# A change to a kernel

A Trainium2 kernel in raw Bass. Each change is traced through the code before it is run; then its result is given, and at the end why.

## The inputs

From the reference program:

~~~python
kernel_name = 'mk_adaln_d1_jaxref_r8_967b26'
~~~

The reference program's inputs, by name, type and shape:

~~~text
L0_attn_x: float32 [1, 2048, 128]
L0_attn_w_qkv: float32 [384, 128]
L0_attn_w_gated: float32 [128, 128]
L0_attn_w_proj: float32 [128, 128]
L0_attn_gn_weight: float32 [128]
L0_attn_gn_bias: float32 [128]
L0_ffn_weight_q: int8 [128, 128]
L0_ffn_weight_scale: float32 [128]
L0_ffn_bias: float32 [128]
L0_c: float32 [1, 128]
L0_wmod: float32 [128, 768]
~~~

## The kernel

This version passes the check below. Parts that the changes do not touch are left out, as marked.

~~~python
from contextlib import ExitStack
import numpy as np
import concourse.bass as bass
from concourse import mybir
F32 = mybir.dt.float32
BF16 = mybir.dt.bfloat16
I32 = mybir.dt.int32
ALU = mybir.AluOpType
ACT = mybir.ActivationFunctionType
AX = mybir.AxisListType
P = 128
T = 2048
C = 128
H, D = 16, 8
L = 32
NJ = P // L
NG = H // NJ
TILES = T // P
GT = 2
GROUPS = TILES // GT
GW = GT * P
NC = GW // L
EARLY = 4
SLOTS = NC + 1
LN_EPS = 1e-5
Q_EPS = 1e-6
Q_MAX = 127.0
ROUND = 12582912.0
WIDTHS = dict(ident=P, ropec=TILES * 2 * D, ropes=TILES * 2 * D, mask=P, qdec=L, vdec=H, jmask=NJ, kmask=L,
# ... lines 30 to 34 left out
CONSTS = _n
def constants():
# ... lines 37 to 43 left out
    def table(first, second):
        return np.concatenate([first, second], axis=1)
# ... lines 46 to 54 left out
    c = {
# ... lines 56 to 58 left out
        "mask": mask.reshape(P, P),
        "qdec": gamma[head_of][:, None] ** pos[None, :],
        "vdec": gamma[None, :] ** (L - p % L)[:, None],
        "jmask": (head_of % NJ)[:, None] == np.arange(NJ)[None, :],
        "kmask": ((head_of % NJ)[:, None] == (pos // D)[None, :]) * D ** -0.5,
        "decay": np.where(np.arange(SLOTS)[None, :] == 0, 0.0, gamma[head_of][:, None] ** float(L)),
        "heads": (head_of[:, None] == head_of[None, :]) / -float(D),
    }
    return np.concatenate([np.asarray(c[k], np.float32) for k in WIDTHS], axis=1)
def build(nc, x, wqkv, wgate, wproj, gnw, gnb, wq8, wscale, fbias, cvec, wmod, consts, out):
    with ExitStack() as ctx:
        def sb(name, shape, dt=F32):
            return ctx.enter_context(nc.sbuf_tensor(name, shape, dt))
        def sem(name):
            return ctx.enter_context(nc.semaphore(name))
        X = sb("X", [P, TILES, C])
        K = sb("K", [P, CONSTS])
# ... lines 76 to 96 left out
        gscale = sb("gscale", [P, C])
        gbias = sb("gbias", [P, C])
        wf0 = sb("wf0", [C, C])
        wf = sb("wf", [C, C])
# ... lines 101 to 107 left out
        XN = sb("XN", [P, 2, GT, C])
        HT = sb("HT", [C, GROUPS, GW])
        SG = sb("SG", [C, T])
        T1 = sb("T1", [P, 2, 2 * C])
        T2 = sb("T2", [P, 2, 2 * C])
        QK = sb("QK", [P, 2, GT, 2 * C])
        VD = sb("VD", [P, 2, GT, C])
        QG = sb("QG", [C, 2, NG, GW])
        KX = sb("KX", [C, 2, NC, NJ, L])
        VX = sb("VX", [P, 2, NC, NG, L])
        VB = sb("VB", [P, 2, GT, NJ, C])
        AM = sb("AM", [P, 3, NJ * P])
        KV = sb("KV", [C, 2, L, SLOTS])
        SC = sb("SC", [C, 2, L, SLOTS])
        DEC = sb("DEC", [C, L, SLOTS])
        Y = sb("Y", [C, T])
        SGY = sb("SGY", [C, T])
        gst = sb("gst", [C, GROUPS, 6])
        gmv = sb("gmv", [C, 2])
        ghead = sb("ghead", [C, 2])
        nmw = sb("nmw", [C, 1])
        WpW = sb("WpW", [C, C])
        WpB = sb("WpB", [C, C])
        WpN = sb("WpN", [C, C])
        WA = sb("WA", [C, C])
        WB = sb("WB", [C, C])
        gsq = sb("gsq", [C, 1])
        gve = sb("gve", [C, 1])
        grs = sb("grs", [C, 1])
        X2 = sb("X2", [P, 4, GT, C])
        XB = sb("XB", [P, 6, GT, C])
        st2 = sb("st2", [P, TILES, 6])
        mv2 = sb("mv2", [P, TILES, 2])
        ve2 = sb("ve2", [P, TILES])
        rs2 = sb("rs2", [P, TILES])
        nb2 = sb("nb2", [P, TILES])
        Z = sb("Z", [P, 2, GT, C])
        ZC = sb("ZC", [P, 2, GT, C])
        H2 = sb("H2", [P, 3, GT, C])
        am = sb("am", [P, TILES])
        xs = sb("xs", [P, TILES])
        rx = sb("rx", [P, TILES])
        U = sb("U", [P, 2, GT, C])
        rbias = sb("rbias", [P, 2])
        XQ = sb("XQ", [C, 2, GW], BF16)
        OUT = sb("OUT", [P, 4, GT, C])
        def bank(name):
            return ctx.enter_context(nc.psum_tensor(name, [P, 512], F32))
        pH = bank("pH")
        pQ = [bank("pQ0"), bank("pQ1")]
        pR = bank("pR")
        pK = bank("pK")
        pA = [bank("pA0"), bank("pA1")]
        pY = bank("pY")
        pP = [pA[0], pA[1], pY, pH]
        pU = [pR, pK]
        pF = [pQ[0], pQ[1]]
        pT = [pA[0], pA[1]]
        pL = [pY, pH]
        x_loaded = [sem(f"x_loaded{g}") for g in range(GROUPS)]
        consts_loaded = sem("consts_loaded")
        ident_loaded = sem("ident_loaded")
        mod_loaded = sem("mod_loaded")
        mod_rows_loaded = sem("mod_rows_loaded")
        weights_loaded = sem("weights_loaded")
        out_weights_loaded = sem("out_weights_loaded")
        dve_set = sem("dve_set")
        qg_zeroed, vb_zeroed, vx_zeroed = sem("qg_zeroed"), sem("vb_zeroed"), sem("vx_zeroed")
        silu_ready, silu_rows = sem("silu_ready"), sem("silu_rows")
        mod_psum, mcol_ready, mrow_ready = sem("mod_psum"), sem("mcol_ready"), sem("mrow_ready")
        mod_step = sem("mod_step")
        gates_ready = sem("gates_ready")
        ln1_stats, ln1_mv, ln1_ve, ln1_rstd = sem("ln1_stats"), sem("ln1_mv"), sem("ln1_ve"), sem("ln1_rstd")
        xn_ready, ht_psum, ht_ready = sem("xn_ready"), sem("ht_psum"), sem("ht_ready")
        qkv_psum, qkv_read = sem("qkv_psum"), sem("qkv_read")
        g_psum, g_ready = sem("g_psum"), sem("g_ready")
        rope_parts, qk_ready, vd_ready = sem("rope_parts"), sem("qk_ready"), sem("vd_ready")
        qt_psum, kt_psum, kx_ready = sem("qt_psum"), sem("kt_psum"), sem("kx_ready")
        qg_first, qg_ready = sem("qg_first"), sem("qg_ready")
        warm_zeroed = sem("warm_zeroed")
        vb_loaded = [sem("vb_loaded0"), sem("vb_loaded1")]
        vx_ready = sem("vx_ready")
        kv_psum, kv_ready, states_ready = sem("kv_psum"), sem("kv_ready"), sem("states_ready")
        a_psum, a_ready, y_partial = sem("a_psum"), sem("a_ready"), sem("y_partial")
        y_psum, y_ready, gn_stats = sem("y_psum"), sem("y_ready"), sem("gn_stats")
        gn_step, gn_psum, gn_ve, gn_rstd = sem("gn_step"), sem("gn_psum"), sem("gn_ve"), sem("gn_rstd")
        gate_ready, prep_step, gated_y = sem("gate_ready"), sem("prep_step"), sem("gated_y")
        wa_ready, wb_ready = sem("wa_ready"), sem("wb_ready")
        proj_psum, x2_ready = sem("proj_psum"), sem("x2_ready")
        xb_ready = sem("xb_ready")
        ln2_stats, ln2_mv, ln2_ve, ln2_rstd = sem("ln2_stats"), sem("ln2_mv"), sem("ln2_ve"), sem("ln2_rstd")
        nb2_ready = sem("nb2_ready")
        z_ready, zc_ready, h2_ready = sem("z_ready"), sem("zc_ready"), sem("h2_ready")
        amax_ready, xs_ready, rx_ready = sem("amax_ready"), sem("xs_ready"), sem("rx_ready")
        u_ready, u_psum, xq_ready = sem("u_ready"), sem("u_psum"), sem("xq_ready")
# ... lines 203 to 209 left out
        def _(sp):
            def load_x(g):
                sp.dma_start(X[:, GT * g:GT * g + GT, :], x_tiles[:, GT * g:GT * g + GT, :]).then_inc(x_loaded[g], 16)
            load_x(0)
            sp.dma_start(Cc[:], cvec).then_inc(mod_loaded, 16)
            sp.dma_start(Wmod[:, 0:2 * C], wmod[:, 0:2 * C]).then_inc(mod_loaded, 16)
            sp.dma_start(K[:, 0:P], consts[:, 0:P]).then_inc(ident_loaded, 16)
            sp.dma_start(Wqkv[:], wqkv).then_inc(weights_loaded, 16)
            load_x(1)
            sp.dma_start(K[:, P:CONSTS], consts[:, P:CONSTS]).then_inc(consts_loaded, 16)
            sp.dma_start(Wg[:], wgate).then_inc(weights_loaded, 16)
            load_x(2)
            sp.dma_start(Wmod[:, 2 * C:6 * C], wmod[:, 2 * C:6 * C]).then_inc(mod_rows_loaded, 16)
            for g in range(3, GROUPS):
                load_x(g)
            sp.dma_start(Wp[:], wproj).then_inc(out_weights_loaded, 16)
            sp.dma_start(W8[:], wq8).then_inc(out_weights_loaded, 16)
            sp.dma_start(Gn[:, 0:1], gnw).then_inc(out_weights_loaded, 16)
            sp.dma_start(Gn[:, 1:2], gnb).then_inc(out_weights_loaded, 16)
            sp.dma_start(Frow[:, 0, :], wscale.partition_broadcast(P)).then_inc(out_weights_loaded, 16)
            sp.dma_start(Frow[:, 1, :], fbias.partition_broadcast(P)).then_inc(out_weights_loaded, 16)
            def spread_v(g):
                b = g % 2
                sp.wait_ge(vd_ready, GT * (g + 1))
                if g >= 2:
                    sp.wait_ge(kv_psum, g - 1)
                for m in range(NJ):
                    rows = slice(L * m, L * m + L)
                    sp.dma_start(VB[rows, b, :, m, :], VD[rows, b, :, :]).then_inc(vb_loaded[b], 16)
            sp.wait_ge(vb_zeroed, 1)
            for g in range(GROUPS):
                spread_v(g)
            for g in range(GROUPS - 1):
                sp.wait_ge(out_ready, GT * (g + 1))
                sp.dma_start(out_tiles[:, GT * g:GT * g + GT, :], OUT[:, g % 4, :, :]).then_inc(out_stored[g % 4], 16)
            for i in range(GT):
                n = GT * (GROUPS - 1) + i
                sp.wait_ge(out_ready, n + 1)
                sp.dma_start(out_tiles[:, n, :], OUT[:, (GROUPS - 1) % 4, i, :]).then_inc(last_stored, 16)
            for b in range(4):
                sp.wait_ge(out_stored[b], 16 * ((GROUPS - 2 - b) // 4 + 1))
            sp.wait_ge(last_stored, 16 * GT)
        @block.gpsimd
        def _(pool):
# ... lines 254 to 257 left out
            def ln1_root(g):
                t = slice(GT * g, GT * g + GT)
                pool.wait_ge(ln1_mv, GT * (g + 1))
                pool.tensor_scalar(ve1[:, t], mv1[:, t, 1], LN_EPS, None, ALU.add).then_inc(ln1_ve, 1)
                pool.wait_ge(ln1_ve, g + 1)
                pool.tensor_tensor(rs1[:, t], ve1[:, t], expo[:], ALU.pow).then_inc(ln1_rstd, 1)
            def ln2_root(g):
                t = slice(GT * g, GT * g + GT)
                pool.wait_ge(ln2_ve, g + 1)
                pool.tensor_tensor(rs2[:, t], ve2[:, t], expo[:], ALU.pow).then_inc(ln2_rstd, 1)
            def add_rotations(g):
                for i in range(GT):
                    n = GT * g + i
                    pool.wait_ge(rope_parts, 2 * (n + 1))
                    if g >= 2:
                        pool.wait_ge(kv_psum, g - 1)
                    pool.tensor_tensor(QK[:, g % 2, i, :], T1[:, n % 2, :], T2[:, n % 2, :], ALU.add)\
                        .then_inc(qk_ready, 1)
            def gate_y(g):
                pool.wait_ge(y_ready, g + 1)
                pool.wait_ge(g_ready, g + 1)
                t = slice(GW * g, GW * g + GW)
                pool.tensor_tensor(SGY[:, t], Y[:, t], SG[:, t], ALU.mult).then_inc(gated_y, 1)
            def gated_weights():
                pool.wait_ge(gate_ready, 2)
                pool.tensor_tensor(gscale[:], Frow[:, 0, :], gate[:, 1, :], ALU.mult).then_inc(prep_step, 1)
                pool.tensor_tensor(WpG[:], Wp[:], gate[:, 0, :], ALU.mult).then_inc(prep_step, 1)
                pool.tensor_tensor(gbias[:], Frow[:, 1, :], gate[:, 1, :], ALU.mult).then_inc(gates_ready, 1)
                pool.wait_ge(prep_step, 1)
                pool.tensor_tensor(wf[:], wf0[:], gscale[:], ALU.mult).then_inc(prep_step, 1)
            def normed_weights():
                pool.wait_ge(prep_step, 2)
                pool.tensor_scalar(WpW[:], WpG[:], Gn[:, 0:1], None, ALU.mult).then_inc(gates_ready, 1)
                pool.tensor_scalar(WpB[:], WpG[:], Gn[:, 1:2], None, ALU.mult).then_inc(gates_ready, 1)
            def split_weights(k):
                part, rest, after = [(0, wf, wf1), (1, wf1, wf2), (2, wf2, None)][k]
                pool.wait_ge(prep_step, 3 + 2 * k)
                ins = pool.tensor_copy(wpart[:, part, :], rest[:])
                if after is None:
                    ins.then_inc(gates_ready, 1)
                else:
                    ins.then_inc(prep_step, 1)
                    pool.wait_ge(prep_step, 4 + 2 * k)
                    pool.tensor_tensor(after[:], rest[:], wpart[:, part, :], ALU.subtract).then_inc(prep_step, 1)
            pool.memset(QG[:, 0], 0.0)
            ln1_root(0)
            ln1_root(1)
            pool.memset(QG[:, 1], 0.0).then_inc(qg_zeroed, 1)
            add_rotations(0)
            ln1_root(2)
# ... lines 308 to 311 left out
                    gate_y(g - 1)
                if g + 2 < GROUPS:
                    add_rotations(g + 2)
                if g + 4 < GROUPS:
                    ln1_root(g + 4)
                if g == 3:
                    gated_weights()
                if g == 4:
                    normed_weights()
                if g in (5, 6, 7):
                    split_weights(g - 5)
            pool.wait_ge(gn_ve, 1)
            pool.tensor_tensor(grs[:], gve[:], expo[:, 0:1], ALU.pow).then_inc(gn_rstd, 1)
            for g in range(EARLY, GROUPS):
                gate_y(g)
            def add_bias(g):
                if g >= 6:
                    pool.wait_ge(out_ready, GT * (g - 5))
                pool.tensor_tensor(XB[:, g % 6], X2[:, g % 4], gbias[:, None, :].to_broadcast([P, GT, C]),
                                   ALU.add).then_inc(xb_ready, 1)
            def add_shift(g):
                pool.wait_ge(zc_ready, g + 1)
                if g >= 3:
                    pool.wait_ge(u_ready, GT * (g - 2))
                pool.tensor_tensor(H2[:, g % 3], ZC[:, g % 2], mrow[:, 1:2, :].to_broadcast([P, GT, C]), ALU.add)\
                    .then_inc(h2_ready, 1)
            for g in range(GROUPS + 1):
                if 2 <= g:
                    add_shift(g - 2)
                if g < GROUPS:
                    ln2_root(g)
                if g >= 1:
                    add_bias(g - 1)
            add_shift(GROUPS - 1)
        @block.scalar
        def _(act):
            act.wait_ge(mod_loaded, 32)
            act.activation(silu_c[:], Cc[:], ACT.Silu).then_inc(silu_ready, 1)
            def norm_in(g):
                act.wait_ge(mcol_ready, 2)
                act.wait_ge(ht_psum, g + 1)
                act.activation(HT[:, g, :], pH[:, 0:GW], ACT.Identity, bias=mcol[:, 0:1], scale=mcol[:, 1:2])\
                    .then_inc(ht_ready, 1)
            def gate_in(g):
                act.wait_ge(g_psum, g + 1)
                act.activation(SG[:, GW * g:GW * g + GW], pH[:, GW:2 * GW], ACT.Silu).then_inc(g_ready, 1)
            def late_gates_in(k):
                act.wait_ge(g_psum, EARLY + 2 * (k + 1))
                t = GW * (EARLY + 2 * k)
                act.activation(SG[:, t:t + 2 * GW], pQ[k][:], ACT.Silu).then_inc(g_ready, 2)
            def spread_k(g):
                act.wait_ge(consts_loaded, 16)
                act.wait_ge(kt_psum, g + 1)
                if g >= 2:
                    act.wait_ge(a_psum, GT * (g - 1))
                for j in range(NJ):
                    act.activation(KX[:, g % 2, :, j, :], pK[:, 0:GW].rearrange("p (n t) -> p n t", t=L), ACT.Copy,
                                   scale=const["jmask"][:, j:j + 1])\
                        .then_inc(kx_ready, 1)
            def spread_v(g, chunks=range(NJ)):
                b = g % 2
                act.wait_ge(vx_zeroed, 1)
                act.wait_ge(vd_ready, GT * (g + 1))
                if g >= 2:
                    act.wait_ge(y_psum, g - 1)
                src = VD[:, b].rearrange("p i (q c) -> p i q c", q=NG)
                for m in chunks:
                    for j in range(NJ):
                        act.copy(VX[L * j:L * j + L, b, m::NJ, :, D * j:D * j + D],
                                 src[L * m:L * m + L, :, :, D * j:D * j + D]).then_inc(vx_ready, 1)
            def spread_q(g):
                act.wait_ge(qg_zeroed, 1)
                act.wait_ge(qt_psum, g + 1)
                if g >= 2:
                    act.wait_ge(y_psum, g - 1)
                for q in range(NG):
                    rows = slice(L * q, L * q + L)
                    act.copy(QG[rows, g % 2, q, :], pR[rows, 0:GW]).then_inc(qg_ready, 1)
            norm_in(0)
            norm_in(1)
            spread_v(0, range(NJ // 2))
            spread_k(0)
            gate_in(0)
            spread_v(0, range(NJ // 2, NJ))
            gate_in(1)
            spread_q(1)
            norm_in(2)
            spread_k(1)
            spread_v(1)
            gate_in(2)
            norm_in(3)
            for g in range(1, GROUPS):
                if g + 1 < GROUPS:
                    spread_q(g + 1)
                    spread_k(g + 1)
                    spread_v(g + 1)
                if g + 2 < EARLY:
                    gate_in(g + 2)
                if g + 3 < GROUPS:
                    norm_in(g + 3)
            def keep_x2(g):
                act.wait_ge(proj_psum, g + 1)
                if g >= 4:
                    act.wait_ge(xb_ready, g - 3)
                    act.wait_ge(zc_ready, g - 3)
                act.copy(X2[:, g % 4], pP[g % 4][:, 0:GW].rearrange("p (i c) -> p i c", i=GT)).then_inc(x2_ready, 1)
            def normed_x(g):
                act.wait_ge(nb2_ready, g + 1)
                if g >= 2:
                    act.wait_ge(zc_ready, g - 1)
                for i in range(GT):
                    n = GT * g + i
                    act.activation(Z[:, g % 2, i, :], X2[:, g % 4, i, :], ACT.Identity, bias=nb2[:, n:n + 1],
                                   scale=rs2[:, n:n + 1]).then_inc(z_ready, 1)
            def quantize(g):
                b = g % 2
                act.wait_ge(rx_ready, g + 1)
                if g >= 2:
                    act.wait_ge(u_psum, g - 1)
                for i in range(GT):
                    n = GT * g + i
                    act.activation(U[:, b, i, :], H2[:, g % 3, i, :], ACT.Identity, bias=rbias[:, 0:1],
                                   scale=rx[:, n:n + 1]).then_inc(u_ready, 1)
            def unbias_tile(i):
                act.wait_ge(u_psum, GROUPS - 1 + i + 1)
                act.activation(XQ[:, (GROUPS - 1) % 2, P * i:P * i + P], pT[i][:, 0:P], ACT.Identity,
                               bias=rbias[:, 1:2]).then_inc(xq_ready, 1)
            def unbias(g):
                b = g % 2
                act.wait_ge(u_psum, g + 1)
                if g >= 2:
                    act.wait_ge(ffn_psum, g - 1)
                act.activation(XQ[:, b, :], pU[b][:, 0:GW], ACT.Identity, bias=rbias[:, 1:2]).then_inc(xq_ready, 1)
            late_gates_in(0)
            act.wait_ge(gates_ready, 2)
            act.wait_ge(gn_rstd, 1)
            act.activation(WA[:], WpW[:], ACT.Copy, scale=grs[:]).then_inc(wa_ready, 1)
            late_gates_in(1)
            keep_x2(0)
            keep_x2(1)
            for g in range(1, GROUPS):
                if g >= 3:
                    quantize(g - 3)
                normed_x(g - 1)
                if g + 1 < GROUPS:
                    keep_x2(g + 1)
                if g >= 3:
                    unbias(g - 3)
            normed_x(GROUPS - 1)
            quantize(GROUPS - 3)
            quantize(GROUPS - 2)
            unbias(GROUPS - 3)
            quantize(GROUPS - 1)
            unbias(GROUPS - 2)
            for i in range(GT):
                unbias_tile(i)
        @block.vector
        def _(dve):
            def ln1(g):
                dve.wait_ge(x_loaded[g], 16)
                for i in range(GT):
                    n = GT * g + i
                    dve.bn_stats(st1[:, n, :], X[:, n, :]).then_inc(ln1_stats, 1)
                for i in range(GT):
                    n = GT * g + i
                    dve.wait_ge(ln1_stats, n + 1)
                    dve.bn_aggr(mv1[:, n, :], st1[:, n, :]).then_inc(ln1_mv, 1)
            def ln1_apply(g):
                dve.wait_ge(ln1_rstd, g + 1)
                if g >= 2:
                    dve.wait_ge(ht_psum, g - 1)
                for i in range(GT):
                    n = GT * g + i
                    dve.tensor_scalar(XN[:, g % 2, i, :], X[:, n, :], mv1[:, n, 0:1], rs1[:, n:n + 1],
                                      ALU.subtract, ALU.mult).then_inc(xn_ready, 1)
            ropec = const["ropec"].rearrange("p (n a d) -> p n a d", n=TILES, a=2)
            ropes = const["ropes"].rearrange("p (n a r i) -> p n a r i", n=TILES, a=2, r=2)
            def rope(g, i):
# ... lines 490 to 492 left out
                ps = pQ[n % 2]
                dve.wait_ge(qkv_psum, n + 1)
                if n >= 2:
                    dve.wait_ge(qk_ready, n - 1)
                dve.tensor_tensor(T1[:, n % 2, :].rearrange("p (a h d) -> p a h d", a=2, h=H),
                                  ps[:, 0:2 * C].rearrange("p (a h d) -> p a h d", a=2, h=H),
                                  ropec[:, n, :, None, :].to_broadcast([P, 2, H, D]), ALU.mult)\
                    .then_inc(rope_parts, 1)
                for a in range(2):
                    src = ps[:, C * a:C * a + C].rearrange("p (h r i) -> p h r i", h=H, r=2)
                    ins = dve.tensor_tensor(
                        T2[:, n % 2, C * a:C * a + C].rearrange("p (h r i) -> p h r i", h=H, r=2),
                        src[:, :, ::-1, :], ropes[:, n, a, None, :, :].to_broadcast([P, H, 2, D // 2]), ALU.mult)
                ins.then_inc(rope_parts, 1)
            def decay_v(g, i):
                b, n = g % 2, GT * g + i
                ps = pQ[n % 2]
                if i == 0 and g >= 2:
                    dve.wait_ge(vb_loaded[b], 16 * NJ * (g // 2))
                    dve.wait_ge(vx_ready, NJ * NJ * (g - 1))
                dve.tensor_tensor(VD[:, b, i, :].rearrange("p (h d) -> p h d", h=H),
                                  ps[:, 2 * C:3 * C].rearrange("p (h d) -> p h d", h=H),
                                  const["vdec"][:, :, None].to_broadcast([P, H, D]), ALU.mult)\
                    .then_inc(vd_ready, 1)
            def decay_y(g):
                dve.wait_ge(y_psum, g + 1)
                dve.tensor_tensor(Y[:, GW * g:GW * g + GW].rearrange("p (n t) -> p n t", t=L),
                                  pY[:, 0:GW].rearrange("p (n t) -> p n t", t=L),
                                  const["qdec"][:, None, :].to_broadcast([C, NC, L]), ALU.mult).then_inc(y_ready, 1)
            def states(g):
                b = g % 2
# ... lines 524 to 527 left out
                else:
                    dve.wait_ge(states_ready, g)
                    dve.tensor_copy(KV[:, b, :, 0], SC[:, 1 - b, :, NC]).then_inc(kv_ready, 1)
                dve.wait_ge(kv_psum, g + 1)
                dve.tensor_tensor(KV[:, b, :, 1:SLOTS].rearrange("p e n -> p n e"),
                                  pR[:, GW:2 * GW].rearrange("p (n e) -> p n e", e=L),
                                  const["kmask"][:, None, :].to_broadcast([C, NC, L]), ALU.mult).then_inc(kv_ready, 1)
                dve.wait_ge(kv_ready, 2 * (g + 1))
                dve.tensor_tensor_scan(SC[:, b].rearrange("p e n -> p (e n)"), DEC[:].rearrange("p e n -> p (e n)"),
                                       KV[:, b].rearrange("p e n -> p (e n)"), 0.0, ALU.mult, ALU.add)\
                    .then_inc(states_ready, 1)
            def mask_scores(n):
                dve.wait_ge(a_psum, n + 1)
                if n >= 3:
                    dve.wait_ge(y_partial, n - 2)
                dve.tensor_tensor(AM[:, n % 3, :].rearrange("p (m t) -> p m t", m=NJ),
                                  pA[n % 2][:].rearrange("p (m t) -> p m t", m=NJ),
                                  const["mask"][:, None, :].to_broadcast([P, NJ, P]), ALU.mult).then_inc(a_ready, 1)
            def group_stats(g):
                dve.wait_ge(y_ready, g + 1)
                dve.bn_stats(gst[:, g, :], Y[:, GW * g:GW * g + GW]).then_inc(gn_stats, 1)
            def gates(k):
                raw = mrow[:, ::3, :]
# ... lines 551 to 554 left out
                elif k == 1:
                    dve.tensor_scalar(cb1[:], mrow[:, 2, :], 1.0, None, ALU.add)
                    dve.wait_ge(mod_step, 4)
                    dve.tensor_scalar(gate_big[:], gate_abs[:], 0.25, None, ALU.max).then_inc(mod_step, 1)
                else:
                    dve.wait_ge(mod_step, 5)
# ... lines 561 to 568 left out
            dve.wait_ge(mod_psum, 1)
            dve.tensor_copy(mcol[:, 0:1], pA[0][:, 0:1]).then_inc(mcol_ready, 1)
            dve.tensor_scalar(mcol[:, 1:2], pA[0][:, 1:2], 1.0, None, ALU.add).then_inc(mcol_ready, 1)
            ln1(1)
            dve.wait_ge(silu_ready, 1)
            dve.memset(silu_b[:], 1.0).then_inc(mod_step, 1)
            dve.wait_ge(mod_step, 1)
            dve.tensor_scalar(silu_b[:], silu_b[:], silu_c[:], None, ALU.mult).then_inc(silu_rows, 1)
            dve.wait_ge(consts_loaded, 16)
            dve.tensor_copy(DEC[:], const["decay"][:, None, :].to_broadcast([C, L, SLOTS])).then_inc(mod_step, 1)
            ln1_apply(1)
            for i in range(GT):
# ... lines 581 to 585 left out
            dve.wait_ge(qg_zeroed, 1)
            for q in range(NG):
                rows = slice(L * q, L * q + L)
                dve.tensor_copy(QG[rows, 0, q, :], pR[rows, 0:GW]).then_inc(qg_first, 1)
            for i in range(GT):
                rope(1, i)
# ... lines 592 to 595 left out
            dve.wait_ge(mod_psum, 2)
            dve.tensor_copy(mrow[:], pY[:].rearrange("p (a c) -> p a c", a=4)).then_inc(mrow_ready, 1)
            mask_scores(1)
            dve.wait_ge(mod_step, 2)
# ... lines 600 to 629 left out
                .then_inc(gn_step, 1)
            dve.tensor_tensor(nmw[:], ghead[:, 0:1], Gn[:, 0:1], ALU.mult).then_inc(gn_step, 1)
            dve.wait_ge(gn_step, 4)
            dve.scalar_tensor_tensor(gve[:], ghead[:, 1:2], -1.0, gsq[:], ALU.mult, ALU.subtract).then_inc(gn_ve, 1)
            dve.wait_ge(gn_step, 5)
            dve.wait_ge(gates_ready, 3)
            dve.tensor_scalar(WpN[:], WpG[:], nmw[:], None, ALU.mult).then_inc(gn_step, 1)
            dve.wait_ge(gn_step, 6)
            dve.wait_ge(gn_rstd, 1)
            dve.scalar_tensor_tensor(WB[:], WpN[:], grs[:], WpB[:], ALU.mult, ALU.add).then_inc(wb_ready, 1)
            def shift(g):
                t = slice(GT * g, GT * g + GT)
                dve.wait_ge(ln2_rstd, g + 1)
                dve.scalar_tensor_tensor(nb2[:, t], mv2[:, t, 0], -1.0, rs2[:, t], ALU.mult, ALU.mult)\
                    .then_inc(nb2_ready, 1)
            def ln2(g):
                dve.wait_ge(x2_ready, g + 1)
                for i in range(GT):
                    dve.bn_stats(st2[:, GT * g + i, :], X2[:, g % 4, i, :]).then_inc(ln2_stats, 1)
                for i in range(GT):
                    n = GT * g + i
                    dve.wait_ge(ln2_stats, n + 1)
                    dve.bn_aggr(mv2[:, n, :], st2[:, n, :]).then_inc(ln2_mv, 1)
                if g >= 1:
                    shift(g - 1)
                t = slice(GT * g, GT * g + GT)
                dve.wait_ge(ln2_mv, GT * (g + 1))
                dve.tensor_scalar(ve2[:, t], mv2[:, t, 1], LN_EPS, None, ALU.add).then_inc(ln2_ve, 1)
            def modulate(g):
                dve.wait_ge(z_ready, GT * (g + 1))
                if g >= 2:
                    dve.wait_ge(h2_ready, g - 1)
                dve.tensor_tensor(ZC[:, g % 2], Z[:, g % 2], cb1[:, None, :].to_broadcast([P, GT, C]), ALU.mult)\
                    .then_inc(zc_ready, 1)
            def finish(g, i):
                b, n = g % 2, GT * g + i
                dve.wait_ge(ffn_psum, g + 1)
                dve.wait_ge(xb_ready, g + 1)
                if g >= 4:
                    dve.wait_ge(out_stored[g % 4], 16)
                dve.scalar_tensor_tensor(OUT[:, g % 4, i, :], pF[b][:, P * i:P * i + P], xs[:, n:n + 1],
                                         XB[:, g % 6, i, :], ALU.mult, ALU.add).then_inc(out_ready, 1)
            def absmax(g):
                t = slice(GT * g, GT * g + GT)
                dve.wait_ge(h2_ready, g + 1)
                dve.tensor_reduce(am[:, t], H2[:, g % 3], AX.X, ALU.max, apply_absolute_value=True)\
                    .then_inc(amax_ready, 1)
            def scale(g):
                t = slice(GT * g, GT * g + GT)
                dve.wait_ge(amax_ready, g + 1)
                dve.tensor_scalar(xs[:, t], am[:, t], Q_EPS, 1.0 / Q_MAX, ALU.max, ALU.mult).then_inc(xs_ready, 1)
            def inverse(g):
                t = slice(GT * g, GT * g + GT)
                dve.wait_ge(xs_ready, g + 1)
                dve.reciprocal(rx[:, t], xs[:, t]).then_inc(rx_ready, 1)
            for g in range(GROUPS):
                ln2(g)
                if g >= 2:
                    absmax(g - 2)
                    if g >= 4:
                        finish(g - 4, 0)
                    scale(g - 2)
                    if g >= 4:
                        finish(g - 4, 1)
                    inverse(g - 2)
                if g >= 1:
                    modulate(g - 1)
            last = GROUPS - 1
            shift(last)
            absmax(last - 1)
            modulate(last)
            scale(last - 1)
            finish(last - 3, 0)
            inverse(last - 1)
            finish(last - 3, 1)
            absmax(last)
            scale(last)
            inverse(last)
            for g in range(last - 2, last):
                for i in range(GT):
                    finish(g, i)
            for i in range(GT):
                n = GT * last + i
                dve.wait_ge(ffn_psum, last + i + 1)
                dve.wait_ge(xb_ready, GROUPS)
                dve.wait_ge(out_stored[last % 4], 16)
                dve.scalar_tensor_tensor(OUT[:, last % 4, i, :], pL[i][:, 0:P], xs[:, n:n + 1],
                                         XB[:, last % 6, i, :], ALU.mult, ALU.add).then_inc(out_ready, 1)
        @block.tensor
        def _(pe):
            ident = const["ident"]
            def keep_warm(n):
                for _ in range(n):
                    pe.matmul(pA[1][:, 0:P], warm[:], warm[:], start=True, stop=True)
            pe.wait_ge(warm_zeroed, 1)
            keep_warm(9)
            pe.wait_ge(mod_loaded, 32)
            pe.wait_ge(silu_ready, 1)
            pe.matmul(pA[0][:, 0:1], Wmod[:, 0:C], silu_c[:], start=True, stop=True)
            pe.matmul(pA[0][:, 1:2], Wmod[:, C:2 * C], silu_c[:], start=True, stop=True).then_inc(mod_psum, 1)
            def transpose_x(g):
                pe.wait_ge(ident_loaded, 16)
                pe.wait_ge(xn_ready, GT * (g + 1))
                if g >= 1:
                    pe.wait_ge(ht_ready, g)
                if g >= 2:
                    pe.wait_ge(g_ready, min(g, EARLY))
                for i in range(GT):
                    ins = pe.transpose(pH[:, P * i:P * i + P], XN[:, g % 2, i, :], ident)
                ins.then_inc(ht_psum, 1)
            def project_qkv(g, i):
                n = GT * g + i
                pe.wait_ge(weights_loaded, 32)
                pe.wait_ge(ht_ready, g + 1)
                if n >= 2:
                    pe.wait_ge(vd_ready, n - 1)
                pe.matmul(pQ[n % 2][:, 0:3 * C], HT[:, g, P * i:P * i + P], Wqkv[:], start=True, stop=True)\
                    .then_inc(qkv_psum, 1)
            def q_spread(g):
                if g == 0:
                    pe.wait_ge(qg_first, NG)
                else:
                    pe.wait_ge(qg_ready, NG * g)
            def project_gate(g):
                pe.wait_ge(ht_ready, max(g + 1, 2))
                if g >= 1:
                    pe.wait_ge(g_ready, g)
                pe.matmul(pH[:, GW:2 * GW], Wg[:], HT[:, g, :], start=True, stop=True).then_inc(g_psum, 1)
            def late_gate(g):
                k, half = (g - EARLY) // 2, (g - EARLY) % 2
                pe.wait_ge(vd_ready, TILES)
                pe.matmul(pQ[k][:, GW * half:GW * half + GW], Wg[:], HT[:, g, :], start=True, stop=True)\
                    .then_inc(g_psum, 1)
            def transpose_qk(g):
                b = g % 2
                if g == 1:
                    pe.wait_ge(qg_first, NG)
                if g >= 2:
                    pe.wait_ge(kv_ready, 2 * g)
                if g >= 1:
                    pe.wait_ge(kx_ready, NJ * g)
                for i in range(GT):
                    pe.wait_ge(qk_ready, GT * g + i + 1)
                    ins = pe.transpose(pR[:, P * i:P * i + P], QK[:, b, i, 0:C], ident)
                ins.then_inc(qt_psum, 1)
                for i in range(GT):
                    ins = pe.transpose(pK[:, P * i:P * i + P], QK[:, b, i, C:2 * C], ident)
                ins.then_inc(kt_psum, 1)
            def chunk_states(g):
                b = g % 2
                pe.wait_ge(vb_loaded[b], 16 * NJ * (g // 2 + 1))
                q_spread(max(g, 1))
                if g >= 1:
                    pe.wait_ge(kv_ready, 2 * g)
                for i in range(GT):
                    for q in range(NG):
                        ch = slice(L * q, L * q + L)
                        ins = pe.matmul(pR[ch, GW + P * i:GW + P * i + P], QK[:, b, i, C + L * q:C + L * q + L],
                                        VB[:, b, i, :, ch], start=True, stop=True)
                ins.then_inc(kv_psum, 1)
            def scores(g, i):
                b, n = g % 2, GT * g + i
                if n >= 2:
                    pe.wait_ge(a_ready, n - 1)
                for m in range(NJ):
                    t = slice(P * i + L * m, P * i + L * m + L)
                    ins = pe.matmul(pA[n % 2][:, P * m:P * m + P],
                                    KX[:, b, NJ * i + m, :, :].rearrange("p j s -> p (j s)"), QG[:, b, :, t],
                                    start=True, stop=True)
                ins.then_inc(a_psum, 1)
            def times_v(g, i):
                b, n = g % 2, GT * g + i
                pe.wait_ge(a_ready, n + 1)
                for m in range(NJ):
                    k = NJ * i + m
                    for q in range(NG):
                        ins = pe.matmul(pY[L * q:L * q + L, L * k:L * k + L], VX[:, b, k, q, :],
                                        AM[:, n % 3, P * m + L * q:P * m + L * q + L],
                                        start=(k == 0), stop=False, skip_group_check=True)
                ins.then_inc(y_partial, 1)
            def times_states(g, i):
                b = g % 2
                pe.wait_ge(states_ready, g + 1)
                for k in range(NJ * i, NJ * i + NJ):
                    for q in range(NG):
                        ins = pe.matmul(pY[L * q:L * q + L, L * k:L * k + L], SC[:, b, :, k],
                                        QG[:, b, q, L * k:L * k + L], start=False, stop=True, skip_group_check=True)
                if i == GT - 1:
                    ins.then_inc(y_psum, 1)
            transpose_x(0)
            keep_warm(2)
            for i in range(GT):
                project_qkv(0, i)
            transpose_x(1)
            pe.wait_ge(mod_rows_loaded, 16)
            pe.wait_ge(silu_rows, 1)
            pe.matmul(pY[:], silu_b[:], Wmod[:, 2 * C:6 * C], start=True, stop=True).then_inc(mod_psum, 1)
            transpose_qk(0)
            project_qkv(1, 0)
            project_gate(0)
            project_qkv(1, 1)
            pe.wait_ge(mcol_ready, 2)
            for g in range(GROUPS):
                q_spread(g)
                pe.wait_ge(kx_ready, NJ * (g + 1))
                scores(g, 0)
                if g == 0:
# ... lines 837 to 842 left out
                else:
# ... lines 844 to 846 left out
                    pe.wait_ge(y_ready, g)
                pe.wait_ge(vx_ready, NJ * NJ * (g + 1))
                times_v(g, 0)
                if g + 2 < GROUPS:
# ... lines 851 to 865 left out
            def residual(g):
                b = g % 4
                if g == 2:
                    pe.wait_ge(y_ready, GROUPS)
                if g == 3:
                    pe.wait_ge(ht_ready, GROUPS)
                if g >= 4:
                    pe.wait_ge(x2_ready, g - 3)
                pe.matmul(pP[b][:, 0:GW], ident, X[:, GT * g:GT * g + GT, :].rearrange("p i c -> p (i c)"),
                          start=True, stop=False, skip_group_check=True)
            def project_out(g):
                b = g % 4
                pe.wait_ge(gated_y, g + 1)
                for i in range(GT):
                    t = slice(GW * g + P * i, GW * g + P * i + P)
                    dst = pP[b][:, P * i:P * i + P]
                    pe.matmul(dst, SG[:, t], WB[:], start=False, stop=False, skip_group_check=True)
                    ins = pe.matmul(dst, SGY[:, t], WA[:], start=False, stop=True, skip_group_check=True)
                ins.then_inc(proj_psum, 1)
            def transpose_u(g):
                b = g % 2
                pe.wait_ge(u_ready, GT * (g + 1))
                if g >= 2:
                    pe.wait_ge(xq_ready, g - 1)
                for i in range(GT):
                    ins = pe.transpose(pU[b][:, P * i:P * i + P], U[:, b, i, :], ident)
                ins.then_inc(u_psum, 1)
            def feed_forward(g):
                b = g % 2
                pe.wait_ge(xq_ready, g + 1)
                if g >= 2:
                    pe.wait_ge(out_ready, GT * (g - 1))
                for i in range(GT):
                    for w in range(3):
                        ins = pe.matmul(pF[b][:, P * i:P * i + P], XQ[:, b, P * i:P * i + P], wpart[:, w, :],
                                        start=(w == 0), stop=(w == 2))
                ins.then_inc(ffn_psum, 1)
            residual(3)
            late_gate(EARLY)
            late_gate(EARLY + 1)
            residual(0)
            pe.wait_ge(gn_step, 2)
            pe.matmul(pR[:, 0:2], const["heads"], gmv[:], start=True, stop=True).then_inc(gn_psum, 1)
            late_gate(EARLY + 2)
            late_gate(EARLY + 3)
# ... lines 911 to 928 left out
            def transpose_tile(i):
                pe.wait_ge(u_ready, GT * (GROUPS - 1) + i + 1)
                pe.wait_ge(x2_ready, GROUPS)
                pe.transpose(pT[i][:, 0:P], U[:, (GROUPS - 1) % 2, i, :], ident).then_inc(u_psum, 1)
            def feed_forward_tile(i):
                pe.wait_ge(xq_ready, GROUPS - 1 + i + 1)
                for w in range(3):
                    ins = pe.matmul(pL[i][:, 0:P], XQ[:, (GROUPS - 1) % 2, P * i:P * i + P], wpart[:, w, :],
                                    start=(w == 0), stop=(w == 2))
                ins.then_inc(ffn_psum, 1)
            transpose_tile(0)
            transpose_tile(1)
# ... lines 941 to 943 left out
def kernel(**inputs):
# ... lines 945 to 965 left out
    args = [nc.dram_tensor(k, v.shape, mybir.dt.from_np(v.dtype), kind="ExternalInput").ap() for k, v in arrays.items()]
    out = nc.dram_tensor("out", (T, C), F32, kind="ExternalOutput").ap()
# ... lines 968 to 971 left out
~~~

## The check

Each version is built for the chip and then run in the instruction-level simulator with its race detector on. The run must end, and the outputs must be finite and agree with the reference within bounds. A version can fail by a data race, a semaphore race, a deadlock, NaN or inf, wrong values, a read of memory that it has not written, or a refusal by the build. The simulator fills memory that was never written with NaN and refuses most reads of bytes that still belong to an earlier tile. The race detector takes semaphore waits and drains, with what follows from them, as order. Queue order serves between TensorE's matmuls and transposes, except in the row-tile case below; on another engine it does not order a compute instruction's write after an earlier compute instruction's read, whatever the distance. It also counts as data races, when nothing orders them, two engines on one PSUM bank and 32-partition quadrant, reads included; two matmuls from different row tiles of one tiling mode into one bank and quadrant; and two Pool instructions in which different Q7 cores both read or both write the same 16 partitions, the cores being counted from each operand's start partition. A wait on an engine's compute instruction covers its earlier compute instructions. Most reads of SBUF or PSUM bytes last written under another tensor's name are refused, padding included.

## Change 1, to the kernel above

~~~diff
--- before.py
+++ after.py
@@ -793,8 +793,10 @@
                     pe.wait_ge(a_ready, n - 1)
                 for m in range(NJ):
                     t = slice(P * i + L * m, P * i + L * m + L)
-                    ins = pe.matmul(pA[n % 2][:, P * m:P * m + P],
-                                    KX[:, b, NJ * i + m, :, :].rearrange("p j s -> p (j s)"), QG[:, b, :, t],
+                    for q in range(NG):
+                        r = slice(L * q, L * q + L)
+                        ins = pe.matmul(pA[n % 2][:, P * m + L * q:P * m + L * q + L],
+                                    KX[r, b, NJ * i + m, :, :].rearrange("p j s -> p (j s)"), QG[r, b, q, t],
                                     start=True, stop=True)
                 ins.then_inc(a_psum, 1)
             def times_v(g, i):
@@ -812,8 +814,9 @@
                 pe.wait_ge(states_ready, g + 1)
                 for k in range(NJ * i, NJ * i + NJ):
                     for q in range(NG):
-                        ins = pe.matmul(pY[L * q:L * q + L, L * k:L * k + L], SC[:, b, :, k],
-                                        QG[:, b, q, L * k:L * k + L], start=False, stop=True, skip_group_check=True)
+                        r = slice(L * q, L * q + L)
+                        ins = pe.matmul(pY[L * q:L * q + L, L * k:L * k + L], SC[r, b, :, k],
+                                        QG[r, b, q, L * k:L * k + L], start=False, stop=True, skip_group_check=True)
                 if i == GT - 1:
                     ins.then_inc(y_psum, 1)
             transpose_x(0)
~~~

### Trace

1. Hunk one, `scores`: one matmul per `m` over all 128 rows becomes `NG` = 4 matmuls, with rows `r = slice(L * q, L * q + L)` of `KX` and `QG`. The destination becomes `pA[n % 2][:, P * m + L * q:P * m + L * q + L]`; `then_inc(a_psum, 1)` stays on the last. Hunk two, `times_states`: `SC` and `QG` are cut to rows `r`; the destination `pY[L * q:L * q + L, L * k:L * k + L]` and `y_psum` stay.

2. Values in `scores`. Is a sum over 32 rows still the whole sum? `pool.memset(QG[:, 0], 0.0)` and its twin clear `QG`. Then only `QG[rows, g % 2, q, :]` with rows 32q to 32q+31 is written, by `act.copy` or, for g = 0, by `dve.tensor_copy`. So plane q is zero outside block q, and the dropped products are zeros. The old moving operand `QG[:, b, :, t]` gave columns ordered q, then t, which is column 32q + t; the new column start matches. The values come out equal.

3. Shapes for g = 0, i = 0, m = 0, q = 1. The stationary operand `KX[32:64, 0, 0, :, :]`, rearranged, is [32, 128]; the moving operand `QG[32:64, 0, 1, 0:32]` is [32, 32]; the output is `pA[0][:, 32:64]`, [128, 32]. Both operands start on partition 32 and contract over 32. For q = 3 the start is 96, and the last m gives columns 480 to 511, still one 2 KiB bank. The tensor engine page admits row positions 0, 32, 64 and 96, so the shapes are legal there.

4. Waits in `scores`. The loop still runs `q_spread(g)` and `pe.wait_ge(kx_ready, NJ * (g + 1))` before `scores(g, 0)`, so the operands are written in full before the reads. `a_psum` still rises once per tile, so the count in `mask_scores`, `dve.wait_ge(a_psum, n + 1)`, is unaffected. Nothing is starved.

5. Order among the new matmuls. At n = 0, m = 0, q = 0 reads rows 0–31 and sits in row group 0; q = 1 reads rows 32–63 and sits in row group 1; q = 2 and q = 3 take groups 2 and 3. Each has 128 stationary columns, so each writes all 128 partitions, all four quadrants, of the single bank `pA[0]`. Do the distinct columns 0–31, 32–63, 64–95 and 96–127 keep them apart? The Trainium skill's PSUM page guards by bank and quadrant, not by address, and says that different row tiles may not access one bank at the same time. It reports that two TensorE writes from different row tiles of one tiling mode into one bank and quadrant raise the collision at four or more columns. Here there are 32.

6. Does something on the queue separate them? Between the matmul of q and that of q + 1 the loop has no `wait_ge`; the only increment is after the whole m loop, on the last instruction. The tensor engine page has matmuls of distinct row groups run concurrently, starting about 4 ns apart, though they start and finish in program order; ordered finishes do not stop overlapping writes. The check excepts row tiles from TensorE queue order. All four are 32 rows by 128 columns, one tiling mode. So q = 0 and q = 1 of the first m conflict, unordered, on `pA[0]`. The same recurs at a middle trip, n = 15 on `pA[1]`, and at the last, n = 15 being also the final tile since `TILES` is 16; n = 7 shows it on `pA[1]` as well.

7. Correction to step 6: n = 15 is the last trip only; n = 7 is the middle one. The conclusion is unchanged.

8. `times_states`. For q, rows 32q pair with output partitions 32q to 32q+31, so the row tiles differ but so do the quadrants of `pY`; the PSUM page lets different quadrants of one bank be accessed together. Two k of equal q share one row tile. `times_v` takes all 128 rows, a different mode, so the same-mode row-tile clause does not cover that pair. Dropped rows of `QG` plane q are zero as in step 2, so the values hold. The waits `states_ready` and `y_psum` are untouched.

9. Weighing: `times_states` looks sound and the arithmetic of `scores` is preserved, but its four row tiles write one bank and the same quadrants with nothing between. That occurs in the first `scores(0, 0)` on every schedule, ahead of any comparison of outputs. A refusal by the builder is less likely, since step 3 found the operands legal. The forecast is a data race on `pA`.

Verdict before the run: it fails with a data race (chance of passing: 4 in 100).

### Result

The version failed with a data race.

~~~text
PsumBankConflict: PSUM bank conflict (core 0): PE WRITE(pA0) and the earlier PE WRITE(pA0) both use PSUM bank 5, partitions 0-31, and nothing orders them: the earlier instruction is PE instruction #28 and engine PE is only synchronized with PE instructions through #24. PSUM collision: two Tensor Engine matmuls from different row tiles (stationary operands at SBUF partitions 0 and 32, tiling mode 32x128) write the same PSUM bank quadrant (partitions 0-127 and 0-127) without ordering. The PE array runs different row tiles of one tiling mode concurrently; on trn2 this is NRT error 1004 (PSUM_COLLISION) at 4 or more fp32 columns per matmul and silently wrong sums at 1-2 columns.
Prior Instruction I-1379 :  PE Matmult wait:S[kx_ready]>=4 out=[dt.float32@pA0_set:[[512, 128], [1, 32]]] in=[dt.float32@QG_set:[[2048, 32], [1, 32]], dt.float32@KX_set:[[2048, 32], [1, 128]]] start_tensor_calc=True stop_tensor_calc=True tile_size=(32, 128) tile_position=(0, 0) 
Current Instruction I-1380 :  PE Matmult out=[dt.float32@pA0_set+32:[[512, 128], [1, 32]]] in=[dt.float32@QG_set+65792:[[2048, 32], [1, 32]], dt.float32@KX_set+65536:[[2048, 32], [1, 128]]] start_tensor_calc=True stop_tensor_calc=True tile_size=(32, 128) tile_position=(32, 0) 
Prior Instruction Traceback:
  File 
~~~

## Trying a fix

Steps 5 and 6 found it: I-1379 and I-1380, q = 0 and q = 1 of the first `m`, stationary partitions 0 and 32, both write `pA0`, bank 5, in mode 32x128. The repair tried here supplies a wait at each change of row tile in `scores`.

~~~diff
--- before.py
+++ after.py
@@ -190,4 +190,5 @@
         kv_psum, kv_ready, states_ready = sem("kv_psum"), sem("kv_ready"), sem("states_ready")
         a_psum, a_ready, y_partial = sem("a_psum"), sem("a_ready"), sem("y_partial")
+        score_rows = sem("score_rows")
         y_psum, y_ready, gn_stats = sem("y_psum"), sem("y_ready"), sem("gn_stats")
         gn_step, gn_psum, gn_ve, gn_rstd = sem("gn_step"), sem("gn_psum"), sem("gn_ve"), sem("gn_rstd")
@@ -792,8 +793,11 @@
                 if n >= 2:
                     pe.wait_ge(a_ready, n - 1)
-                for m in range(NJ):
-                    t = slice(P * i + L * m, P * i + L * m + L)
-                    for q in range(NG):
-                        r = slice(L * q, L * q + L)
+                for q in range(NG):
+                    r = slice(L * q, L * q + L)
+                    if q >= 1:
+                        ins.then_inc(score_rows, 1)
+                        pe.wait_ge(score_rows, (NG - 1) * n + q)
+                    for m in range(NJ):
+                        t = slice(P * i + L * m, P * i + L * m + L)
                         ins = pe.matmul(pA[n % 2][:, P * m + L * q:P * m + L * q + L],
                                     KX[r, b, NJ * i + m, :, :].rearrange("p j s -> p (j s)"), QG[r, b, q, t],
~~~

With q outermost, each tile changes row tile three times, and each change waits for the previous group's last matmul. The counts are 3n + 1 to 3n + 3; `a_psum` stays on the sixteenth matmul. `a_ready` orders reuse of a bank. The risks are one more semaphore and a second fault in `times_states`, where the 32-row tiles follow `times_v` on `pY` in another mode. Its quadrants differ by q, so a pass is likely. Chance of passing: 86 in 100.

The patched version passed the check.

The pass confirms that waits on `score_rows` at each change of row tile cure the fault, and both narrowed contractions stay. The counts 3n + 1 to 3n + 3 need `scores` to be called once per tile in order of n; the calls `scores(g, 1)` stand in lines that are left out, so this rests on the run and not on the printed code. No run tested `times_states` alone; the patched version was not run on a chip. Each wait orders two row tiles that write one bank, so it adds nothing unneeded. It gives up the overlap of the four row tiles within a score tile. No other printed place needs mending.

## Why change 1 failed

The rule that decides the case goes by bank and quadrant: two matmuls from different row tiles of one tiling mode must not write the same one unordered, even in disjoint columns. The check and the Trainium skill's page on PSUM both state it. Before the change, each `m` had one matmul over all 128 rows, so there was no second row tile and queue order served.

The fault is real on a chip: the skill page measured error 1004 for such writes at four or more fp32 columns, and here each matmul has 32.

The trace in hindsight. The forecast was right, and steps 5 and 6 decided it.

Step 6 is false at "a middle trip, n = 15 on `pA[1]`": n = 15 is the last tile, since `TILES` is 2048 / 128 = 16; a middle one is n = 7, also on `pA[1]`. Step 7 corrects this.

Step 3's finding that the shapes are legal is borne out: the build accepted the [32, 128] tiles. Step 8's clearance of `times_states` was not reached in the first run, which stopped in `scores`. The patched version keeps that hunk unchanged and passed, which bears the clearance out under this check. No second fault showed.

To carry over. When a matmul's contraction is cut into pieces that sit on different row tiles of one tiling mode, as the 32-row pieces do here, check whether the pieces write the same PSUM bank and quadrant with nothing that orders them: disjoint columns, zero padding and queue order do not make such writes safe.
